# A change to a kernel

A Trainium2 kernel in raw Bass. Each change is traced through the code before it is run; then its result is given, and at the end why.

## The inputs

From the reference program:

~~~python
kernel_name = 'mk_pixart_seq_d2_seqx_r2_33bc91'
~~~

The reference program's inputs, by name, type and shape:

~~~text
x: float32 [8, 512, 512]
ctx_1024: float32 [8, 77, 512]
cond_1024: float32 [8, 512]
L0_xcond_Wq: float32 [512, 512]
L0_xcond_bq: float32 [512]
L0_xcond_Wkv: float32 [512, 1024]
L0_xcond_bkv: float32 [1024]
L0_xcond_Wp: float32 [512, 512]
L0_xcond_bp: float32 [512]
L0_xcond_Wss_q: float32 [512, 1024]
L0_xcond_bss_q: float32 [1024]
L0_xcond_Wss_kv: float32 [512, 1024]
L0_xcond_bss_kv: float32 [1024]
L1_xcond_W_mod: float32 [512, 3072]
L1_xcond_b_mod: float32 [3072]
L1_xcond_W_qkv: float32 [512, 1536]
L1_xcond_b_qkv: float32 [1536]
L1_xcond_W_proj: float32 [512, 512]
L1_xcond_b_proj: float32 [512]
L1_xcond_W_qc: float32 [512, 512]
L1_xcond_b_qc: float32 [512]
L1_xcond_W_kvc: float32 [512, 1024]
L1_xcond_b_kvc: float32 [1024]
L1_xcond_W_cproj: float32 [512, 512]
L1_xcond_b_cproj: float32 [512]
L1_xcond_W_mlp1: float32 [512, 2048]
L1_xcond_b_mlp1: float32 [2048]
L1_xcond_W_mlp2: float32 [2048, 512]
L1_xcond_b_mlp2: float32 [512]
~~~

## The kernel

This version passes the check below. Parts that the changes do not touch are left out, as marked.

~~~python
from contextlib import ExitStack
from dataclasses import dataclass
from concourse import mybir
F32 = mybir.dt.float32
F32R = mybir.dt.float32r
ALU = mybir.AluOpType
ACT = mybir.ActivationFunctionType
AX_X = mybir.AxisListType.X
P = 128
B, N, D = 8, 512, 512
S = 77
NH, HD = 16, 32
GH = P // HD
G = NH // GH
# ... lines 15 to 19 left out
ST = 3 * HD
ST_MAX = ST + 2
# ... lines 22 to 47 left out
        self.sem, self.base, self.by = sem, base, by
# ... lines 49 to 60 left out
    def wait_ge(self, sem, value):
        if self.passed.get(id(sem), 0) < value:
            self.passed[id(sem)] = value
            self.e.wait_ge(sem, value)
class Turns:
    def __init__(self, banks, free):
        self.banks, self.free, self.given, self.of, self.before = list(banks), free, 0, {}, {}
# ... lines 68 to 70 left out
        before, self.free[bk], self.of[key] = self.free.get(bk), freed_at, bk
        self.before[key] = before
        return bk, before
def braid(*generators):
    left = [g for g in generators if g is not None]
    while left:
        for g in list(left):
            if next(g, StopIteration) is StopIteration:
                left.remove(g)
        if left:
            yield
def weave(*generators):
    for _ in braid(*generators):
        pass
def after(steps, generator):
    for _ in range(steps):
        yield
    yield from generator
def some(steps, generator):
    for _ in range(steps):
        next(generator, None)
        yield
# ... lines 93 to 101 left out
def nothing(*_):
    return None
def raw(ap):
    return ap.bitcast(F32)
class Program:
    def __init__(self, nc, a, out, ctx):
# ... lines 108 to 116 left out
        self.ones = self.at("ones", [P, HD], SMALL + 512)
# ... lines 118 to 127 left out
        self.parts = [tuple(self.at(f"x_{p}{i}", [P, KC, N], at + j * 8 * KB, F32R) for j, p in enumerate(("hi", "lo")))
# ... lines 129 to 143 left out
    def at(self, name, shape, offset, dt=F32):
# ... lines 145 to 149 left out
    def ring(self, *banks):
        return Turns(banks, self.banks_free)
# ... lines 152 to 154 left out
        done = Done(self.sems[name], self.totals[name], by)
        self.totals[name] += n * by
        return done
    def slots(self, name, ring, n, dmas=1):
        return SlotsDone([self.count(f"dma_{name}{i}", len(range(i, n, ring)), 16 * dmas) for i in range(ring)])
# ... lines 160 to 162 left out
class Weights:
    AHEAD = 3
# ... lines 165 to 182 left out
    def stage(self, e, sp, p):
        if p >= len(self.pieces):
            return
        w, (c0, c1), (n0, n1), _, _, _ = self.pieces[p]
        if p >= 4:
            sp.wait_ge(*self.hi(p - 4))
            sp.wait_ge(*self.lo(p - 4))
        e.dma_start(self.view(p), w[c0 * P:c1 * P, n0:n1].rearrange("(c p) n -> p c n", p=P)).then_inc(self.staged.sem(p), 16)
# ... lines 191 to 193 left out
        for done in freed_at:
            act.wait_ge(*done)
        e.copy(hi, self.view(p)).then_inc(self.hi.sem, 1)
    def split_lo(self, e, dve, p):
        _, _, _, hi, lo, _ = self.pieces[p]
        dve.wait_ge(*self.staged(p))
        dve.wait_ge(*self.hi(p))
        e.tensor_tensor(lo, self.view(p), raw(hi), ALU.subtract).then_inc(self.lo.sem, 1)
class Norm:
    STEPS, HEAD = 1 + NT + 1 + NT + KC, 1 + NT + 1 + NT
    def __init__(self, k, source, source_ready, eps, mods, mods_ready, buffers, rings, first=1):
        self.k, self.source, self.source_ready, self.eps, self.mods, self.mods_ready = k, source, source_ready, eps, mods, mods_ready
# ... lines 206 to 211 left out
        self.wide = k.count("scalar_norm_float32", B * KC if mods else 0)
        self.hi, self.lo = k.count("scalar_norm_hi", B * KC), k.count("vector_norm_lo", B * KC)
    def parts(self, b):
        return self.k.parts[b % self.buffers]
    def ring(self, b):
        return self.rings[b >= self.first]
# ... lines 218 to 228 left out
    def vector(self, e, dve, b):
        k = self.k
        xn, stats, mean_var, rstd = k.norm_x, k.norm_stats, k.norm_mean_var, k.norm_rstd
        yield
        dve.wait_ge(*self.loaded(b))
        for t in range(NT):
            e.bn_stats(stats[:, t, :], xn[:, t, :]).then_inc(self.stats.sem, 1)
            yield
        dve.wait_ge(*self.stats(b * NT + NT - 1))
        for t in range(NT):
            e.bn_aggr(mean_var[:, t, :], stats[:, t, :]).then_inc(self.aggregated.sem, 1)
        yield
        dve.wait_ge(*self.aggregated(b * NT + NT - 1))
        dve.wait_ge(*self.rstd(2 * b + 1))
        for t in range(NT):
            e.tensor_scalar(xn[:, t, :], xn[:, t, :], mean_var[:, t, 0:1], rstd[:, t:t + 1],
                            ALU.subtract, ALU.mult).then_inc(self.normed.sem, 1)
            yield
        xh, xl = self.parts(b)
        for c in range(KC):
            i = b * KC + c
            dve.wait_ge(*self.hi(i))
            wide = k.wides[k.wide_turns.of[self, i]][:] if self.mods else k.bank[:, self.ring(b).of[self, i], :]
            e.tensor_tensor(xl[:, c, :], wide, raw(xh[:, c, :]), ALU.subtract).then_inc(self.lo.sem, 1)
            yield
    def gpsimd(self, e, pool, b):
        k = self.k
        for _ in range(1 + NT):
            yield
        pool.wait_ge(*self.aggregated(b * NT + NT - 1))
        e.tensor_scalar(k.norm_rstd[:], k.norm_mean_var[:, :, 1], self.eps, None, ALU.add).then_inc(self.rstd.sem, 1)
        pool.wait_ge(*self.rstd(2 * b))
        e.tensor_tensor(k.norm_rstd[:], k.norm_rstd[:], k.minus_half[:], ALU.pow).then_inc(self.rstd.sem, 1)
        for _ in range(1 + NT + KC):
            yield
    def tensor(self, e, pe, b):
# ... lines 265 to 267 left out
        for c in range(KC):
            i = b * KC + c
            pe.wait_ge(*self.normed(b * NT + NT - 1))
            bk, before = self.ring(b).take((self, i), self.wide(i) if self.mods else self.lo(i))
# ... lines 272 to 277 left out
    def scalar(self, e, act, b, *parts_free):
# ... lines 279 to 281 left out
        xh, _ = self.parts(b)
        for done in parts_free:
            act.wait_ge(*done)
        if self.mods and b == 0:
            act.wait_ge(*self.mods_ready)
        for c in range(KC):
            i = b * KC + c
            bank = k.bank[:, self.ring(b).of[self, i], :]
            act.wait_ge(*self.turned(i))
            if self.mods:
                sc, sh = (MODS.index(m) for m in self.mods)
# ... lines 293 to 302 left out
def three_products(pairs):
    return [(l, r) for lh, ll, rh, rl in pairs for l, r in ((lh, rh), (lh, rl), (ll, rh))]
def product(e, out_ap, pairs, chunk_ready=None, at_once=3):
    terms = three_products(pairs)
# ... lines 307 to 320 left out
class PrepareSteps:
    begin: object = nothing
    silu: object = nothing
    bias: object = idle(1)
    modulation: object = idle(3)
    gates: object = nothing
    split: object = nothing
    statistics: object = nothing
    turn: object = idle(1 + TT + KC)
    modulate: object = idle(KC)
    parts: object = idle(KC)
    keys: object = idle(2 * G)
    values: object = idle(TT)
class Prepare:
    def __init__(self, k, w):
# ... lines 336 to 359 left out
        self.results, self.late_results, self.chains = k.ring(0, 1, 2, 3), k.ring(0, 1), k.ring(6, 7)
        self.place()
    def place(self):
        k, at = self.k, self.k.at
        self.xc = at("prepare_context_rows", [P, TT, D], A_AT)
        self.parts = k.pair("prepare_context", [P, KC, CT], A_AT + 10 * KB, A_AT + 10 * KB + 4 * CT * KC)
# ... lines 366 to 410 left out
    def run(self, s, following):
        def splits(l, first, n):
            for i in range(first, first + n):
                s.split(self.piece_at[l] + i)
                yield
        def modulations(*sources):
            for i in sources:
                yield from s.modulation(i)
        s.begin()
        s.statistics()
        s.silu()
        yield from braid(s.turn(0), after(1 + TT, s.parts(0)), after(1 + TT, splits(1, 0, G)), after(1 + TT, s.bias()))
        yield from braid(s.keys(0), splits(1, G, G), s.turn(1), after(1, modulations(0, 1)), some(10, following))
        yield from braid(s.values(0), modulations(2), modulations(3), after(1, s.modulate()), after(3, some(4, following)))
        yield from braid(s.parts(1), some(9, following), splits(0, 0, 2 * G))
        yield from s.keys(1)
        values = s.values(1)
        yield from braid(some(1, following), some(3, values))
        yield from braid(some(11, following), after(2, slowly(4, values)))
    def late(self, s):
        for i in range(EARLY, len(SOURCES)):
            yield from s.modulation(i)
        s.gates()
    def sync(self, e, sp):
        k = self.k
        def load_modulation(i):
            if i >= 2:
# ... lines 438 to 442 left out
        def begin():
# ... lines 444 to 448 left out
            for p in range(Weights.AHEAD + 1):
                self.w.stage(e, sp, p)
# ... lines 451 to 464 left out
        def split(p):
            if p:
                self.w.stage(e, sp, p + Weights.AHEAD)
        def keys(j):
            yield from self.store_keys(e, sp, j) if j else idle(2 * G)()
        def values(j):
            yield from self.store_values(e, sp, j) if j else idle(TT)()
        return PrepareSteps(begin, modulation=modulation, split=split, keys=keys, values=values)
    def store_keys(self, e, q, j):
        k, l = self.k, 1 - j
        for g in range(G):
            for h in range(2):
# ... lines 477 to 479 left out
                e.dma_start(k.k_ctx[l][:, g * P:(g + 1) * P, h * HALF:(h + 1) * HALF].rearrange("s p t -> p s t"),
                            raw(self.kst[(2 * g + h) % 4][:])).then_inc(self.k_stored[j].sem(2 * g + h), 16)
# ... lines 482 to 489 left out
    def gpsimd(self, e, pool):
        k = self.k
        def begin():
            e.memset(k.ident[:], 0.0).then_inc(self.consts.sem, 1)
            e.memset(k.ones[:], 1.0).then_inc(self.consts.sem, 1)
            e.memset(k.minus_half[:], -0.5).then_inc(self.consts.sem, 1)
            pool.wait_ge(*self.consts(2))
            e.affine_select(out=k.ident[:], in_=k.ident[:], compare_op=ALU.not_equal, fill=1.0, base=0,
                            pattern=[[-1, P]], channel_multiplier=1).then_inc(self.consts.sem, 1)
        def gates():
            pool.wait_ge(*self.gates_copied(0))
            for w in range(4):
                e.dma_start(k.gate_rows[w // 2, w % 2].rearrange("b (c n) -> c b n", n=P),
                            self.gate_turned[w * KC * B:(w + 1) * KC * B, :]).then_inc(self.gates_out.sem, 16)
        def turn(j):
            l = 1 - j
            pool.wait_ge(*self.s_aggr(TT - 1))
            if j:
                pool.wait_ge(*self.s_normed(TT - 1))
            for w, (r, t0, t1) in enumerate(((P, 0, FULL), (CT - FULL * P, FULL, TT))):
                e.tensor_scalar(self.rstd[0:r, t0:t1], self.mean_var[0:r, t0:t1, 1], (1e-5, 1e-6)[l], None,
                                ALU.add).then_inc(self.s_rstd.sem, 1)
                pool.wait_ge(*self.s_rstd(4 * j + 2 * w))
                e.tensor_tensor(self.rstd[0:r, t0:t1], self.rstd[0:r, t0:t1], k.minus_half[0:r, 0:t1 - t0],
                                ALU.pow).then_inc(self.s_rstd.sem, 1)
            for _ in range(1 + TT + KC):
                yield
        def keys(j):
            yield from idle(2 * G)() if j else self.store_keys(e, pool, j)
        def values(j):
            yield from idle(TT)() if j else self.store_values(e, pool, j)
        return PrepareSteps(begin, gates=gates, turn=turn, keys=keys, values=values)
    def vector(self, e, dve):
# ... lines 523 to 585 left out
        def parts(j):
            xh, xl = self.parts
            for c in range(KC):
                dve.wait_ge(*self.t_hi(j * KC + c))
                e.tensor_tensor(xl[:, c, :], self.xT[j][:, c, :], raw(xh[:, c, :]), ALU.subtract).then_inc(self.t_lo.sem, 1)
                yield
        def keys(j):
            bcol = BIAS_AT[("L0_bkv", "L1_b_kvc")[1 - j]]
            for w in range(2 * G):
                i, col = j * 2 * G + w, bcol + w // 2
                tile, before = self.key_slot(j, w)
                dve.wait_ge(*self.k_hi(i))
                dve.wait_ge(*self.bias_copied(0))
                if before:
                    dve.wait_ge(*before)
                e.scalar_tensor_tensor(tile[:, 1, :], k.bank[:, self.results.of["key", i], 0:HALF], k.bias_cols[:, col:col + 1],
                                       raw(tile[:, 0, :]), ALU.add, ALU.subtract).then_inc(self.k_lo.sem, 1)
                yield
# ... lines 604 to 615 left out
        return PrepareSteps(begin, silu, modulation=modulation, split=lambda p: self.w.split_lo(e, dve, p), statistics=statistics,
                            turn=turn, modulate=modulate, parts=parts, keys=keys, values=values)
# ... lines 618 to 621 left out
    def tensor(self, e, pe):
# ... lines 623 to 635 left out
        def modulation(i):
            ring = self.mod_ring(i)
            bk, before = ring.take(("mod", i), self.mod_copied(i))
# ... lines 639 to 648 left out
            bk, before = ring.take(("mod turned", i), self.mod_made(i))
# ... lines 650 to 678 left out
        def keys(j):
            l = 1 - j
            (xh, xl), (wh, wl) = self.parts, self.w_keys[l]
            for g in range(G):
                pe.wait_ge(*self.w.ready(self.piece_at[l] + g))
                for h in range(2):
                    i = j * 2 * G + 2 * g + h
                    bk, before = self.results.take(("key", i), self.k_lo(i))
                    if before:
                        pe.wait_ge(*before)
                    cols, f = slice(h * HALF, (h + 1) * HALF), slice(g * P, (g + 1) * P)
                    whole(product(e, k.bank[:, bk, 0:HALF], [(wh[:, c, f], wl[:, c, f], xh[:, c, cols], xl[:, c, cols])
                                                             for c in range(KC)],
                                  lambda c: pe.wait_ge(*self.t_lo(j * KC + c)))).then_inc(self.kp.sem, 1)
                    yield
        def values(j):
            l = 1 - j
            (xh, xl), (wh, wl) = self.parts, self.w_values[l]
# ... lines 697 to 706 left out
        return PrepareSteps(begin, bias=bias, modulation=modulation, gates=gates, turn=turn, keys=keys, values=values)
    def scalar(self, e, act):
# ... lines 709 to 736 left out
        def parts(j):
            xh, _ = self.parts
            if j:
                act.wait_ge(*self.vp(TT - 1))
            for c in range(KC):
                act.wait_ge(*(self.modulated(2 * c + 1) if j else self.t_wide(2 * c + 1)))
                e.copy(xh[:, c, :], self.xT[j][:, c, :]).then_inc(self.t_hi.sem, 1)
                yield
        def keys(j):
            bcol = BIAS_AT[("L0_bkv", "L1_b_kvc")[1 - j]]
            act.wait_ge(*self.bias_copied(0))
            for w in range(2 * G):
                i, col = j * 2 * G + w, bcol + w // 2
                act.wait_ge(*self.kp(i))
                tile, before = self.key_slot(j, w)
                if before:
                    act.wait_ge(*before)
                e.activation(tile[:, 0, :], k.bank[:, self.results.of["key", i], 0:HALF], ACT.Identity,
                             bias=k.bias_cols[:, col:col + 1], scale=1.0).then_inc(self.k_hi.sem, 1)
                yield
        return PrepareSteps(begin, bias=bias, modulation=modulation, gates=gates, split=lambda p: self.w.split_hi(e, act, p), turn=turn,
                            parts=parts, keys=keys)
@dataclass
class ContextSteps:
    split: object = nothing
    load_keys: object = nothing
    load_diagonals: object = nothing
    load_values: object = nothing
    load_base: object = nothing
    add_base: object = nothing
    fetch: object = idle(1)
    turn: object = idle(Norm.STEPS)
    query: object = idle(4)
    maxima: object = idle(NT)
    max_rows: object = idle(1)
    attend: object = idle(GH)
    finish: object = idle(6)
    project: object = idle(4 * NT)
    values: object = nothing
class CrossAttention:
    LEAD, MAX, ROWS = 4, 3, 2
    HEADS_KEPT = 6
    def __init__(self, k, w, name, layer, ahead, tail, first_banks, first_turns, x_in, x_ready, x_out, eps, mods, mods_ready, wq, bq, wp, bp, at):
        self.k, self.w, self.name, self.layer, self.ahead, self.tail = k, w, name, layer, ahead, tail
# ... lines 781 to 790 stand in the diff
        self.q_hi, self.q_lo = c("scalar_queries_hi", n), c("vector_queries_lo", n)
        self.q_stored, self.q_stacked = k.slots("query_store", 2, n), k.slots("query_stack", 4, n, 3)
        self.smax, self.negmax = c("tensor_scores_for_max", n * NT), c("vector_negated_maxima", n * NT)
        self.rows_turned = c("tensor_turned_maxima", n)
        self.row_hi, self.row_lo = c("scalar_max_row_hi", n), c("vector_max_row_lo", n)
        self.rows_put = k.slots("max_rows", 4, n, 2)
        self.score, self.exp = c("tensor_scores_by_key", n * GH), c("scalar_exponentials", n * GH)
        self.av, self.summed = c("tensor_value_sums", n), c("tensor_exponential_sums", n)
# ... lines 799 to 806 left out
    def place(self):
        k, at, name = self.k, self.at, self.name
        self.q = [k.at(f"{name}_query_stack{i}", [ST_MAX, GH, N], s_at(o), F32R) for i, o in enumerate(at["q"])]
        self.keys = [k.at(f"{name}_key_stack{i}", [ST_MAX, NH, S], o, F32R) for i, o in enumerate(at["keys"])]
# ... lines 811 to 817 left out
    def set_freed(self, parts, q, keys, diagonals, v, bias, p, o, wide, rows, x, context, negated=()):
        self.freed_parts, self.freed_q, self.freed_p, self.freed_v, self.freed_bias = parts, q, p, v, bias
        self.freed_keys, self.freed_diagonals = keys, diagonals
# ... lines 821 to 834 left out
    def run(self, s, following, beside=None):
        turning = {}
        def quarter(n):
# ... lines 838 to 840 left out
            if g == 0:
                turning[b] = s.turn(b)
                return some(1, turning[b])
            if g == 1:
                return some(NT + 1, turning[b])
            if g == 2:
                return after(1, some(NT, turning[b]))
            return after(1 if n >= self.LEAD else 2, turning[b]) if g == 3 else None
        def splits():
            if self.layer:
                s.load_diagonals(0)
            for m in range(G):
                s.split(self.wq_at + m)
                yield
        def base(b):
            s.load_base(b)
            yield
        yield from braid(s.turn(0), after(Norm.HEAD, splits()))
        for n in range(2):
            yield from braid(s.query(n), quarter(n))
        if not self.layer:
            s.load_diagonals(0)
        yield
        weave(s.fetch(0))
        weave(s.fetch(1))
        yield from braid(s.query(2), s.maxima(0), quarter(2))
        yield from braid(s.query(3), s.maxima(1), s.max_rows(0), quarter(3))
        weave(s.fetch(2))
        s.load_keys(0)
        s.load_values(0)
        yield from braid(s.maxima(2), s.max_rows(1))
        s.load_diagonals(1)
        for n, (b, g) in enumerate(SEQ):
            if n < G:
                s.split(self.wp_at + n)
            if g == 0 and b + 1 < B:
                s.load_keys(b + 1)
            if g == 2 and b + 2 < B:
                s.load_diagonals(b + 2)
            side = []
            if g == 1 and b > 0:
                projecting = s.project(b - 1)
            if g > 0 and b > 0:
                tiles = (0, 0, 2, 2)[g]
                part = some(tiles * 4, projecting)
                side += [part] * tiles
            if g == 0 and b > 0:
                side.append(after(1, base(b - 1)))
            if g == 0 and b > 0 and beside:
                side.append(after(1, some(3, beside)))
# ... lines 891 to 894 left out
            if n >= LAST - len(self.ahead):
                side.append(some(self.ahead[n - LAST], following))
            yield from braid(quarter(m) if m < LAST and g == 0 else None, s.attend(n), asking, asking if g >= 2 else None,
# ... lines 898 to 901 left out
            if g == 0 and b + 1 < B:
                s.load_values(b + 1)
            if g == 1 and b > 0:
                s.add_base(b - 1)
            if n == LAST - G:
                s.load_base(B - 1)
            if n == LAST - 2:
                s.add_base(B - 1)
        s.values(LAST - 1)
        yield from s.finish(LAST - 1)
        yield from some(self.tail, following)
        yield from s.project(B - 1)
    def sync(self, e, sp):
        k = self.k
        k_src, v_src = k.k_ctx[self.layer], k.v_ctx[self.layer]
        q_parts = k.q_parts[self.name]
        def load_keys(b):
            if b == 0:
                for done in self.context_stored[0]:
                    sp.wait_ge(*done)
            if b < 2:
                for done in self.freed_keys[b]:
                    sp.wait_ge(*done)
            else:
                sp.wait_ge(*self.score(((b - 2) * G + G - 1) * GH + GH - 1))
            src = k_src[:, :, b * S:(b + 1) * S].rearrange("s (h p) t -> s p h t", p=HD)
            for r, s in ((0, 0), (1, 0), (2, 1)):
                e.dma_start(raw(self.keys[b % 2][r * HD:(r + 1) * HD, :, :]), src[s]).then_inc(self.k_loaded.sem(b), 16)
        def load_diagonals(b):
# ... lines 931 to 933 left out
            if b < 2:
                sp.wait_ge(*self.diagonal_zeros(b))
# ... lines 936 to 938 left out
            for h in range(GH):
                for s in range(2):
                    e.dma_start(raw(self.diagonals[b % 2][h * HD:(h + 1) * HD, :, s, h * S:(h + 1) * S]), src[h, :, :, s]).then_inc(
                        self.d_loaded.sem(b), 16)
        def load_values(b):
# ... lines 944 to 951 left out
        def load_base(b):
# ... lines 953 to 960 left out
            e.dma_start(self.rows(b)[:], self.x_in[b].rearrange("(t p) d -> p t d", p=P)).then_inc(self.x_loaded.sem(b), 16)
        def query(n):
# ... lines 963 to 967 left out
            e.dma_start(q_parts[b, g].rearrange("s f t -> f s t"), raw(k.outs[n % 2][:])).then_inc(self.q_stored.sem(n), 16)
            yield
        def fetch(n):
# ... lines 971 to 977 left out
            for r, s in enumerate((0, 1, 0)):
                e.dma_start(raw(self.q[n % 4][r * HD:(r + 1) * HD, :, :]), q_parts[b, g, s].rearrange(
                    "(h p) t -> p h t", p=HD)).then_inc(self.q_stacked.sem(n), 16)
            yield
        def max_rows(n):
            sp.wait_ge(*self.row_hi(n))
            sp.wait_ge(*self.row_lo(n))
            for w in range(2):
                e.dma_start(raw(self.q[n % 4][ST + w:ST + w + 1].rearrange("a h (t q) -> a (h t) q", q=P)),
                            raw(k.mr[n % 2][:, w, :])).then_inc(self.rows_put.sem(n), 16)
            yield
        def project(b):
            for _ in range(4 * NT - 1):
                yield
            sp.wait_ge(*self.added(b * NT + NT - 1))
            e.dma_start(self.x_out[b].rearrange("(t p) d -> p t d", p=P), self.rows(b)[:]).then_inc(self.x_stored.sem(b), 16)
            yield
        return ContextSteps(lambda p: self.w.stage(e, sp, p + Weights.AHEAD), load_keys, load_diagonals, load_values,
                            load_base, fetch=fetch, turn=lambda b: self.norm.sync(e, sp, b), query=query, max_rows=max_rows,
                            project=project)
    def gpsimd(self, e, pool):
        k = self.k
        def add_base(b):
            pool.wait_ge(*self.x_loaded(b))
            pool.wait_ge(*self.bias_loaded(0))
            rows = self.rows(b)
            for t in range(NT):
                e.tensor_tensor(rows[:, t, :], rows[:, t, :], self.bias_tile[:], ALU.add).then_inc(self.based.sem, 1)
        def load_diagonals(b):
            if b < 2:
# ... lines 1008 to 1022 stand in the diff
            for _ in range(3):
                yield
            out = k.outs[n % 2]
            dve.wait_ge(*self.q_hi(n))
            e.scalar_tensor_tensor(out[:, 1, :], k.bank[:, self.query_ring(n).of["query", n], :], k.bias_cols[:, col:col + 1],
                                   raw(out[:, 0, :]), ALU.add, ALU.subtract).then_inc(self.q_lo.sem, 1)
            yield
        def maxima(n):
# ... lines 1031 to 1043 left out
        def max_rows(n):
            bk = self.max_banks.of["rows", n]
            dve.wait_ge(*self.row_hi(n))
            e.tensor_tensor(k.mr[n % 2][:, 1, :], k.bank[0:GH * NT, bk, 0:P], raw(k.mr[n % 2][:, 0, :]),
                            ALU.subtract).then_inc(self.row_lo.sem, 1)
            yield
        def finish(n):
# ... lines 1051 to 1053 left out
            e.transpose(k.turned[:], k.bank[:, self.pairs.of["sums", n], :]).then_inc(self.sums_turned.sem, 1)
# ... lines 1055 to 1070 left out
            e.tensor_tensor(o[:, 1, :], w[:], raw(o[:, 0, :]), ALU.subtract).then_inc(self.heads_lo.sem, 1)
        def project(b):
            for t in range(NT):
                i = b * NT + t
                for _ in range(3):
                    yield
                bk = self.products.of["project", i]
                dve.wait_ge(*self.projected(i))
                dve.wait_ge(*self.based(i))
# ... lines 1080 to 1086 stand in the diff
        k = self.k
        (qh, ql), (ph, pl) = self.w_q, self.w_p
        def query(n):
            b, g = SEQ[n]
            xh, xl = self.norm.parts(b)
            bk, before = self.query_ring(n).take(("query", n), self.q_lo(n))
            if before:
                pe.wait_ge(*before)
            pe.wait_ge(*self.w.ready(self.wq_at + g))
            f = slice(g * P, (g + 1) * P)
            mm = yield from product(e, k.bank[:, bk, :], [(qh[:, c, f], ql[:, c, f], xh[:, c, :], xl[:, c, :]) for c in range(KC)],
                                    self.norm.chunk(pe, b))
# ... lines 1099 to 1120 left out
        def attend(n):
# ... lines 1122 to 1125 left out
            pe.wait_ge(*self.key_ones(min(b, 1)))
            for h in range(GH):
# ... lines 1128 to 1131 left out
                e.matmul(k.bank[0:S, bk, :], self.keys[b % 2][0:ST_MAX, g * GH + h, :], self.q[n % 4][0:ST_MAX, h, :],
# ... lines 1133 to 1136 left out
        def values(n):
            b, g = SEQ[n]
            bk, before = self.pairs.take(("heads", n), self.heads_copied(n))
# ... lines 1140 to 1147 left out
            bk, before = self.pairs.take(("sums", n), self.sums_turned(n))
            if before:
                pe.wait_ge(*before)
            for h in range(GH):
                mm = e.matmul(k.bank[h * HD:(h + 1) * HD, bk, :], k.ones[0:S, :], self.p[:, (n * GH + h) % self.HEADS_KEPT, :],
                              start=True, stop=True)
            mm.then_inc(self.summed.sem, 1)
        def project(b):
            for t in range(NT):
# ... lines 1157 to 1163 left out
                mm = yield from product(e, k.bank[:, bk, :], [(o[c][:, 0, r], o[c][:, 1, r], ph[:, c, :], pl[:, c, :]) for c in range(KC)])
                mm.then_inc(self.projected.sem, 1)
                yield
        return ContextSteps(turn=lambda b: self.norm.tensor(e, pe, b), query=query, maxima=maxima, max_rows=max_rows,
                            attend=attend, project=project, values=values)
    def scalar(self, e, act):
        k = self.k
        def turn(b):
            return self.norm.scalar(e, act, b, *((self.q_product(b * G - 1),) if b else self.freed_parts))
# ... lines 1173 to 1208 left out
        def finish(n):
# ... lines 1210 to 1217 left out
            e.copy(k.o_wide[n % 2][:], k.bank[:, self.pairs.of["heads", n], :]).then_inc(self.heads_copied.sem, 1)
# ... lines 1219 to 1228 left out
        return ContextSteps(split=lambda p: self.w.split_hi(e, act, p), turn=turn, query=query, max_rows=max_rows,
                            attend=attend, finish=finish)
@dataclass
class QkvSteps:
    begin: object = nothing
    split: object = nothing
    turn: object = idle(Norm.STEPS)
    product: object = nothing
    value: object = nothing
class Qkv:
    STEPS_AT = {0: 1, 2: 2, 3: 2, 4: 1, 5: 2, 6: 2, 7: 1}
    def __init__(self, k, w, x_in, x_ready, mods_ready):
        self.k, self.w = k, w
        self.proj, self.turns = k.ring(5, 0, 1), k.ring(6, 7)
        self.norm = Norm(k, x_in, x_ready, 1e-6, ("a_scale", "a_shift"), mods_ready, 2, (k.ring(2, 3), self.turns))
# ... lines 1244 to 1259 left out
    def set_freed(self, parts, v, bias, third_out):
        self.freed_parts, self.freed_v, self.freed_bias, self.freed_third = parts, v, bias, third_out
    def run(self, s, following):
        s.begin()
        def splits():
            for m in range(G):
                s.split(self.w_at + m)
                yield
        yield from braid(s.turn(0), after(Norm.HEAD, splits()))
        for b in range(B):
            turning = s.turn(b + 1) if b + 1 < B else iter(())
            for m in range(2 * G):
                if b == 0:
                    s.split(self.w_at + G + m)
# ... lines 1274 to 1276 left out
                if b >= B - 3:
                    weave(some(2 if b == B - 1 else 1, following))
                elif b == B - 4 and m == G:
                    next(following)
                yield
            for t in range(NT):
                s.value(b, t)
                next(turning, None)
                if b >= B - 3:
                    weave(some(2 if b == B - 1 else 1, following))
                yield
            weave(turning)
            if B - 6 < b < B - 3:
                next(following)
    def sync(self, e, sp):
# ... lines 1292 to 1296 left out
        def product(b, m):
# ... lines 1298 to 1301 left out
            e.dma_start(dst[b, m % G].rearrange("s f t -> f s t"), raw(k.outs[self.slot(i)][:])).then_inc(self.stored.sem(i), 16)
# ... lines 1303 to 1306 left out
        return QkvSteps(begin, lambda p: self.w.stage(e, sp, p + Weights.AHEAD), lambda b: self.norm.sync(e, sp, b), product, value)
    def gpsimd(self, e, pool):
        return QkvSteps(turn=lambda b: self.norm.gpsimd(e, pool, b))
    def vector(self, e, dve):
        k = self.k
        def product(b, m):
            i, col = b * 2 * G + m, BIAS_AT["L1_b_qkv"] + m
            o = k.outs[self.slot(i)]
            dve.wait_ge(*self.hi(i))
            e.scalar_tensor_tensor(o[:, 1, :], k.bank[:, self.proj.of["qk", i], :], k.bias_cols[:, col:col + 1],
                                   raw(o[:, 0, :]), ALU.add, ALU.subtract).then_inc(self.lo.sem, 1)
        def value(b, t):
            i = b * NT + t
            dve.wait_ge(*self.v_product(i))
            dve.wait_ge(*self.bias_loaded(0))
            if i >= 3:
                dve.wait_ge(*self.v_stored(i - 3))
            else:
                for done in self.freed_v:
                    dve.wait_ge(*done)
            e.tensor_tensor(self.v[i % 3][:], k.bank[:, self.proj.of["value", i], :], self.bias_tile[:],
                            ALU.add).then_inc(self.v_added.sem, 1)
        return QkvSteps(split=lambda p: self.w.split_lo(e, dve, p), turn=lambda b: self.norm.vector(e, dve, b),
                        product=product, value=value)
    def tensor(self, e, pe):
        k = self.k
        def qk(b, m):
            i, f = b * 2 * G + m, slice((m % G) * P, (m % G + 1) * P)
            (wh, wl), (xh, xl) = self.w_qkv[m // G], self.norm.parts(b)
# ... lines 1336 to 1339 left out
            whole(product(e, k.bank[:, bk, :], [(wh[:, c, f], wl[:, c, f], xh[:, c, :], xl[:, c, :]) for c in range(KC)],
                          self.norm.chunk(pe, b))).then_inc(self.product.sem, 1)
        def value(b, t):
            i, r = b * NT + t, slice(t * P, (t + 1) * P)
            (wh, wl), (xh, xl) = self.w_qkv[2], self.norm.parts(b)
# ... lines 1345 to 1350 left out
        return QkvSteps(turn=lambda b: self.norm.tensor(e, pe, b), product=qk, value=value)
    def scalar(self, e, act):
        k = self.k
        def turn(b):
            return self.norm.scalar(e, act, b, *((self.v_product((b - 1) * NT - 1),) if b >= 2 else self.freed_parts[b]))
# ... lines 1356 to 1367 left out
        return QkvSteps(split=lambda p: self.w.split_hi(e, act, p), turn=turn, product=product)
@dataclass
class SelfSteps:
    split: object = nothing
    fetch: object = nothing
    load_values: object = nothing
    load_base: object = nothing
    add_base: object = nothing
# ... lines 1376 to 1380 left out
    values: object = nothing
    sum_pair: object = nothing
class SelfAttention:
    FETCH, MAX, ROWS = 3, 2, 1
    AHEAD = (1, 5, 4, 8, 6)
    def __init__(self, k, w, x_in, x_out, wp):
        self.k, self.w, self.x_in, self.x_out, self.wp = k, w, x_in, x_out, wp
        n, c = LAST, k.count
        self.key_ones = c("vector_self_key_ones", 4)
# ... lines 1390 to 1406 left out
        self.scores, self.max_banks, self.products, self.last_products = k.ring(0, 1), k.ring(2, 3, 4), k.ring(5), k.ring(0, 1)
        self.heads, self.sums = k.ring(6), k.ring(7)
        self.q = [k.at(f"self_query_stack{i}", [ST_MAX, GH, N], s_at(at), F32R) for i, at in enumerate((0, 16, 80, 48))]
        self.keys = [k.at(f"self_key_stack{i}", [ST_MAX, GH, N], s_at(at + 8), F32R) for i, at in enumerate((0, 16, 80, 48))]
# ... lines 1411 to 1427 left out
    def run(self, s, following):
        for n in range(self.FETCH):
            s.fetch(n)
            if n == self.FETCH - 1:
                s.load_values(0)
            yield
        yield from s.maxima(0)
        yield from braid(s.maxima(1), after(4, s.max_rows(0)))
        yield from braid(s.maxima(2), after(4, s.max_rows(1)))
        for n, (b, g) in enumerate(SEQ):
            if n < G:
                s.split(self.wp_at + n)
            if n + 1 < LAST:
                s.load_values(n + 1)
# ... lines 1442 to 1444 left out
            if g == 1 and b > 0:
                s.add_base(b - 1)
                projecting = s.project(b - 1)
            if g > 0 and b > 0:
                tiles = (0, 1, 2, 1)[g]
                part = after(4 if g == 1 else 0, some(tiles * 4, projecting))
                side += [part] * tiles
            if n >= LAST - len(self.AHEAD):
                side.append(some(self.AHEAD[n - LAST], following))
            yield from braid(s.attend(n), s.finish(n - 1) if n else None, s.maxima(n + self.MAX) if 0 < n < LAST - self.MAX else None,
# ... lines 1455 to 1460 left out
        yield from braid(s.finish(LAST - 1), some(6, following))
        s.add_base(B - 1)
        yield from braid(s.project(B - 1), some(9, following))
    def sync(self, e, sp):
        k = self.k
        def load_values(n):
# ... lines 1467 to 1476 left out
        def load_base(b):
# ... lines 1478 to 1482 left out
            e.dma_start(k.x[:], self.x_in[b].rearrange("(t p) d -> p t d", p=P)).then_inc(self.x_loaded.sem, 16)
            for w in range(2):
                e.dma_start(self.gate[:, w, :], k.gate_rows[0, w, b].partition_broadcast(P)).then_inc(self.gate_loaded.sem, 16)
        def fetch(n):
# ... lines 1487 to 1494 left out
            for r, s in enumerate((0, 1, 0)):
                e.dma_start(raw(self.q[n % 4][r * HD:(r + 1) * HD, :, :]), k.q_parts["self"][b, g, s].rearrange(
                    "(h p) t -> p h t", p=HD)).then_inc(self.q_fetched.sem(n), 16)
            for r, s in enumerate((0, 0, 1)):
                e.dma_start(raw(self.keys[n % 4][r * HD:(r + 1) * HD, :, :]), k.k_self[b, g, s].rearrange(
                    "(h p) t -> p h t", p=HD)).then_inc(self.k_fetched.sem(n), 16)
        def max_rows(n):
            sp.wait_ge(*self.row_hi(n))
            sp.wait_ge(*self.row_lo(n))
            for w in range(2):
                e.dma_start(raw(self.q[n % 4][ST + w:ST + w + 1].rearrange("a h (t q) -> a (h t) q", q=P)),
                            raw(k.mr[n % 2][:, w, :])).then_inc(self.rows_put.sem(n), 16)
# ... lines 1507 to 1513 left out
        return SelfSteps(lambda p: self.w.stage(e, sp, p + Weights.AHEAD), fetch, load_values, load_base,
                         max_rows=max_rows, project=project)
    def gpsimd(self, e, pool):
        k = self.k
        def add_base(b):
# ... lines 1519 to 1548 left out
        return SelfSteps(add_base=add_base, attend=attend, project=project, values=values)
    def vector(self, e, dve):
        k = self.k
        def fetch(n):
# ... lines 1553 to 1556 left out
            e.memset(raw(self.keys[n][ST:ST_MAX]), 1.0).then_inc(self.key_ones.sem, 1)
# ... lines 1558 to 1570 left out
        def max_rows(n):
            dve.wait_ge(*self.row_hi(n))
            e.tensor_tensor(k.mr[n % 2][:, 1, :], k.bank[0:GH * NT, self.max_banks.of["rows", n], 0:P],
                            raw(k.mr[n % 2][:, 0, :]), ALU.subtract).then_inc(self.row_lo.sem, 1)
            yield
        def finish(n):
# ... lines 1577 to 1596 left out
            e.tensor_tensor(o[:, 1, :], w[:], raw(o[:, 0, :]), ALU.subtract).then_inc(self.heads_lo.sem, 1)
# ... lines 1598 to 1612 left out
        return SelfSteps(lambda p: self.w.split_lo(e, dve, p), fetch, maxima=maxima, max_rows=max_rows, finish=finish,
                         project=project)
    def tensor(self, e, pe):
        k = self.k
        ph, pl = self.w_p
        def maxima(n):
            pe.wait_ge(*self.q_fetched(n))
            pe.wait_ge(*self.k_fetched(n))
            for t in range(NT):
                for h in range(GH):
# ... lines 1623 to 1626 left out
                    e.matmul(k.bank[:, bk, :], self.q[n % 4][0:ST, h, t * P:(t + 1) * P], self.keys[n % 4][0:ST, h, :],
# ... lines 1628 to 1636 left out
        def attend(n):
            pe.wait_ge(*self.rows_put(n))
            pe.wait_ge(*self.key_ones(min(n, 3)))
            for kt in range(NT):
                for h in range(GH):
# ... lines 1642 to 1645 left out
                    e.matmul(k.bank[:, bk, :], self.keys[n % 4][0:ST_MAX, h, kt * P:(kt + 1) * P],
                             self.q[n % 4][0:ST_MAX, h, :], start=True, stop=True).then_inc(self.score.sem, 1)
# ... lines 1648 to 1669 left out
        def sum_pair(n, j):
# ... lines 1671 to 1681 left out
            for kt in tiles:
                for h in range(GH):
                    if paired:
                        pe.wait_ge(*self.paired((2 * n + j) * GH + h))
                    mm = e.matmul(k.bank[h * HD:(h + 1) * HD, bk, :], k.ones[:], self.p[kt][:, h, :],
                                  start=kt == 0, stop=kt == tiles[-1] and j == 1)
            mm.then_inc(self.summed.sem, 1)
        def project(b):
            for t in range(NT):
# ... lines 1691 to 1697 left out
                mm = yield from product(e, k.bank[:, bk, :], [(o[c][:, 0, r], o[c][:, 1, r], ph[:, c, :], pl[:, c, :]) for c in range(KC)])
# ... lines 1699 to 1749 left out
class MlpSteps:
    split: object = nothing
    turn: object = idle(Norm.STEPS)
    load: object = nothing
    up: object = nothing
    down: object = nothing
    add_base: object = nothing
    residual: object = nothing
class Mlp:
    LAG = 3
    UP_AHEAD = 3
    def __init__(self, k, w, x_in, x_ready, mods_ready, w_up, w_down):
        self.k, self.w, self.x_in, self.w_up, self.w_down = k, w, x_in, w_up, w_down
        self.banks, self.acc = k.ring(0, 1, 2, 3), k.ring(4, 5, 6, 7)
        self.norm = Norm(k, x_in, x_ready, 1e-6, ("m_scale", "m_shift"), mods_ready, 2, (k.ring(2, 3), self.banks))
# ... lines 1765 to 1773 left out
        self.parts = [k.parts[0], k.pair("mlp_x1", [P, KC, N], A_O, A_O + 8 * KB)]
# ... lines 1775 to 1777 left out
        self.norm.parts = lambda b: self.parts[b % 2]
# ... lines 1779 to 1800 left out
    def run(self, s):
        def splits():
            for i in range(self.UP_AHEAD):
                s.split(at + i)
                yield
        at = self.up_at[0]
# ... lines 1807 to 1837 left out
    def sync(self, e, sp):
        k = self.k
        def load(b):
# ... lines 1841 to 1845 left out
            e.dma_start(k.x[:], self.x_in[b].rearrange("(t p) d -> p t d", p=P)).then_inc(self.x_loaded.sem, 16)
# ... lines 1847 to 1858 left out
    def gpsimd(self, e, pool):
        k = self.k
        def add_base(b):
            pool.wait_ge(*self.x_loaded(b))
            pool.wait_ge(*self.gate_loaded(b))
            for t in range(NT):
                e.tensor_tensor(k.x[:, t, :], k.x[:, t, :], self.gt[:, 1, :], ALU.add).then_inc(self.based.sem, 1)
        return MlpSteps(turn=lambda b: self.norm.gpsimd(e, pool, b), add_base=add_base)
    def vector(self, e, dve):
        k = self.k
        def up(b, j):
            i = b * JC + j
            h = k.outs[self.hidden_slot(i)]
            dve.wait_ge(*self.hi(i))
            e.tensor_tensor(h[:, 1, :], k.wides[k.wide_turns.of["up", i]][:], raw(h[:, 0, :]), ALU.subtract).then_inc(self.lo.sem, 1)
        def residual(b):
            for t in range(NT):
                i = b * NT + t
                dve.wait_ge(*self.down(self.last_step(b, t)))
                dve.wait_ge(*self.gate_loaded(b))
                dve.wait_ge(*self.based(i))
                rows = k.wides[k.wide_turns.of["gated", i]]
                dve.wait_ge(*k.wide_turns.before["gated", i])
                e.tensor_tensor(rows[:], k.bank[:, self.acc.of["acc", i], :], self.gt[:, 0, :], ALU.mult).then_inc(self.gated.sem, 1)
                dve.wait_ge(*self.gated(i))
                e.tensor_tensor(k.x[:, t, :], rows[:], k.x[:, t, :], ALU.add).then_inc(self.added.sem, 1)
        return MlpSteps(lambda p: self.w.split_lo(e, dve, p), lambda b: self.norm.vector(e, dve, b), up=up, residual=residual)
    def tensor(self, e, pe):
        k = self.k
        def up(b, j):
# ... lines 1889 to 1894 left out
            whole(product(e, k.bank[:, bk, :], [(uh[:, c, :], ul[:, c, :], xh[:, c, :], xl[:, c, :]) for c in range(KC)],
                          self.norm.chunk(pe, b))).then_inc(self.up.sem, 1)
# ... lines 1897 to 1912 left out
        return MlpSteps(turn=lambda b: self.norm.tensor(e, pe, b), up=up, down=down)
# ... lines 1914 to 1948 left out
class Whole:
    PIECES = 4 * G + 2 * (G + KC) + 3 * G + KC + 2 * JC
    def __init__(self, k):
# ... lines 1952 to 1992 left out
        l0.set_freed(parts=(prepare.mod_product(EARLY - 1),),
                     q=((prepare.vp(TT - 1),),) * 2 + ((prepare.vp(2 * TT - 1),),) * 2,
                     keys=((prepare.t_lo(KC - 1),),) * 2, diagonals=((), keys_stored),
# ... lines 1996 to 1998 left out
        qkv.set_freed(parts=((l0.q_product(last),), (l0_score(last), l0.x_stored(B - 1))), v=(l0.projected(tiles - NT),), bias=(late_mods,),
                      third_out=(l0.based(tiles), prepare.mod_turned(len(SOURCES) - 1), prepare.gates_out(3)))
# ... lines 2001 to 2011 left out
        cross.set_freed(parts=(qkv.v_product(tiles - NT),), q=((self_score(last - 1),),) * 2 + ((self_score(last),),) * 2,
                        keys=((self_score(last - 2),), (attention.projected(tiles),)),
# ... lines 2014 to 2018 left out
        mlp.set_freed(parts=((cross.q_product(last),), (cross.projected(tiles),)), x=(cross.x_stored(B - 1),),
                      gt=(attention.av(LAST * NT - 1),), wides=(attention.added(tiles),) * 2,
                      third_out=(cross.based(tiles),))
# ... lines 2022 to 2027 left out
        for stage in (self.prepare.run(s.prepare, l0), l0, qkv, attention, cross, mlp):
# ... lines 2029 to 2037 left out
    def vector(self, e):
        dve = Port(e)
        self.run(AllSteps(self.prepare.vector(e, dve), self.l0.vector(e, dve), self.qkv.vector(e, dve),
                          self.attention.vector(e, dve), self.cross.vector(e, dve), self.mlp.vector(e, dve)))
    def gpsimd(self, e):
        pool = Port(e)
        self.run(AllSteps(self.prepare.gpsimd(e, pool), self.l0.gpsimd(e, pool), self.qkv.gpsimd(e, pool),
                          self.attention.gpsimd(e, pool), self.cross.gpsimd(e, pool), self.mlp.gpsimd(e, pool)))
    def sync(self, e):
        sp = Port(e)
        self.run(AllSteps(self.prepare.sync(e, sp), self.l0.sync(e, sp), self.qkv.sync(e, sp),
                          self.attention.sync(e, sp), self.cross.sync(e, sp), self.mlp.sync(e, sp)))
        for done in self.k.all_dmas():
# ... lines 2051 to 2080 left out
~~~

## The check

Each version is built for the chip and then run in the instruction-level simulator with its race detector on. The run must end, and the outputs must be finite and agree with the reference within bounds. A version can fail by a data race, a semaphore race, a deadlock, NaN or inf, wrong values, a read of memory that it has not written, or a refusal by the build. The simulator fills memory that was never written with NaN and refuses most reads of bytes that still belong to an earlier tile.

## Change 1, to the kernel above

~~~diff
--- before.py
+++ after.py
@@ -781,10 +781,10 @@
         self.x_in, self.x_out, self.wq, self.bq, self.wp, self.bp, self.at = x_in, x_out, wq, bq, wp, bp, at
         self.products, self.first_products = k.ring(4, 5), k.ring(*first_banks)
         self.scores, self.max_banks, self.pairs = k.ring(0, 1), k.ring(2, 3), k.ring(6, 7)
-        self.norm = Norm(k, x_in, x_ready, eps, mods, mods_ready, 1, (k.ring(*first_turns), self.pairs), 2)
+        self.norm = Norm(k, x_in, x_ready, eps, mods, mods_ready, 1, (k.ring(*first_turns), self.pairs), 1 + layer)
         n, c = LAST, k.count
         self.bias_loaded = c("dma_projection_bias", 1, 16)
-        self.key_ones, self.diagonal_zeros = c("vector_key_ones", 2), c("pool_diagonal_zeros", 2)
+        self.key_ones, self.diagonal_zeros = c("pool_key_ones", 2), c("pool_diagonal_zeros", 2)
         self.k_loaded, self.v_loaded = k.slots("key_stack", 2, B, 3), k.slots("values", 2, B)
         self.d_loaded = k.slots("key_diagonals", 2, B, 2 * GH)
         self.q_product = c("tensor_queries", n)
@@ -1008,15 +1008,15 @@
                 for done in self.freed_diagonals[b]:
                     pool.wait_ge(*done)
                 e.memset(raw(self.diagonals[b][:]), 0.0).then_inc(self.diagonal_zeros.sem, 1)
-        return ContextSteps(load_diagonals=load_diagonals, add_base=add_base,
-                            turn=lambda b: self.norm.gpsimd(e, pool, b))
-    def vector(self, e, dve):
-        k = self.k
         def load_keys(b):
             if b < 2:
                 for done in self.freed_keys[b]:
-                    dve.wait_ge(*done)
+                    pool.wait_ge(*done)
                 e.memset(raw(self.keys[b][ST:ST_MAX]), 1.0).then_inc(self.key_ones.sem, 1)
+        return ContextSteps(load_keys=load_keys, load_diagonals=load_diagonals, add_base=add_base,
+                            turn=lambda b: self.norm.gpsimd(e, pool, b))
+    def vector(self, e, dve):
+        k = self.k
         def query(n):
             b, g = SEQ[n]
             col = BIAS_AT[self.bq] + g
@@ -1080,7 +1080,7 @@
                 rows = self.rows(b)
                 e.tensor_tensor(rows[:, t, :], k.bank[:, bk, :], rows[:, t, :], ALU.add).then_inc(self.added.sem, 1)
                 yield
-        return ContextSteps(split=lambda p: self.w.split_lo(e, dve, p), load_keys=load_keys,
+        return ContextSteps(split=lambda p: self.w.split_lo(e, dve, p),
                             turn=lambda b: self.norm.vector(e, dve, b),
                             query=query, maxima=maxima, max_rows=max_rows, finish=finish, project=project)
     def tensor(self, e, pe):
~~~

### Trace

1. The diff, hunk by hunk.
- Hunk 1a: the last `Norm` argument, `first`, goes from `2` to `1 + layer`. It touches `ring(b)` and so the PSUM banks of the norm turns: `first_turns` or `self.pairs = k.ring(6, 7)`.
- Hunk 1b: the count `key_ones` is renamed from `"vector_key_ones"` to `"pool_key_ones"`, still 2 increments per instance.
- Hunk 2: `load_keys`, with its waits on `freed_keys[b]` and the memset of `self.keys[b][ST:ST_MAX]`, moves from VectorE to GpSimd.
- Hunk 3: the vector steps lose `load_keys`, which falls back to `nothing`.

2. Which instance changes? `store_keys` uses `l = 1 - j` and the `keys` steps the biases `("L0_bkv", "L1_b_kvc")[1 - j]`, so `l0` has layer 0 and `cross` layer 1. For `cross`, `first` = 2 as before. For `l0`, `first` = 1. With `self.rings[b >= self.first]`: b=0 stays on `first_turns`, b=1 moves to `pairs`, b=2..7 were already on `pairs`. Four turns move: i = 4, 5, 6, 7.

3. When does `l0`'s turn(1) run? `quarter(n)` is braided with `query(0..3)` before the main loop: g=0 takes 1 step, g=1 takes NT+1 = 5, g=2 takes NT = 4. That is the 10 steps of `HEAD`. At n=3, `after(2, turning[b])` runs the KC = 4 turns. The line that sets b in `quarter` is left out; its use next to `s.turn(0)` places the first four quarters on batch 1. These turns come before the first `attend`, so no heads or sums take of `pairs` precedes them.

4. Where does `Prepare.run` stand then? Counting the steps of `l0.run` pulled through `following`:
- turn(0) lasts 14 steps, so its braid yields 14 times: steps 1..14, pulled by `some(10)` and `some(4)`.
- query(0) and query(1) have 4 steps each, and quarter(1) has 5; with the bare `yield` that is about 10 steps, pulled by `some(9)` and `some(1)`.
- query(2), query(3) with quarter(3) = 2+4 = 6 steps, and maxima take `some(11, following)`, braided with `after(2, slowly(4, values))`.

So turns 4..7 overlap `values(1)` of Prepare, and `late` (the remaining modulations and the gates) is still to come.

5. Could banks 6 and 7 still belong to Prepare? Prepare has `self.chains = k.ring(6, 7)`. Every ring is `Turns(banks, self.banks_free)`, with one shared dict. The take does `before, self.free[bk], self.of[key] = self.free.get(bk), freed_at, bk`. A take on bank 6 therefore returns the release of the last taker of bank 6, whichever ring it came through. `Norm.tensor` takes with `freed_at` = `self.wide(i) if self.mods else self.lo(i)`. The last reader of the bank without mods is the VectorE subtract, which runs after `dve.wait_ge(*self.hi(i))` and increments `lo`. The ScalarE and VectorE reads are thus ordered, and the next taker waits for both. The wait on `before` in `Norm.tensor` is left out. The printed takes in `keys`, `query` and `values` all follow with `if before: pe.wait_ge(*before)`.

6. Could a chain be open on 6 or 7 across a yield when turn 4 takes the bank? The uses of `chains` and the body of `mod_ring` are left out. The printed results of Prepare's keys go through `self.results`, banks 0..3. Modulations 0..3 end in the third braid, well before `some(11)`. The `late` call site is left out; in `l0` its only visible slot is `beside`, at g == 0, b > 0, where `pairs` is already in use from n=0. No printed line puts a live Prepare group on 6 or 7 during step 4's window.

7. Ring rotation. Four extra takes on a two-bank ring run 6, 7, 6, 7, an even count. The later heads and sums banks keep their parity. `first_turns` loses four takes, and its own last takes become those of turns 2 and 3. Each later taker waits on whatever release the dict holds. Readers look up `ring(b).of[self, i]` on the same ring, so the bank names agree across engines.

8. Is the memset legal on GpSimd? The operand is SBUF, partitions 96..97 (ST = 96, ST_MAX = 98), an fp32 view through `raw`. The start is a quadrant boundary, and the Trainium skill, "GPSIMD Engine Reference", lists `memset` and bars only PSUM. Both partitions fall to core 6. That page warns that consecutive Pool instructions are no barrier between cores; the memset reads nothing, and the neighbouring Pool work writes `diagonals`, `norm_rstd` and `rows`.

9. Ordering of those bytes. Earlier owners are closed by `pool.wait_ge(*done)` over `freed_keys[b]`, the same list as before. The reader is closed by `pe.wait_ge(*self.key_ones(min(b, 1)))`, values base+1 and base+2, both incremented from one queue in order b=0, 1. The sync DMAs write partitions 0..95 only. The removed VectorE waits guarded only the memset.

10. Could Pool's new waits deadlock? For `l0` the wait is `prepare.t_lo(KC - 1)`, long passed. For `cross` b=0 waits `self_score(last - 2)` and b=1 `attention.projected(tiles)`. All engines walk the same `run`, so the producers are issued earlier in the common order, and the sync queue waits for the same values at the same point. The new name adds no count: two increments per instance on one engine.

11. No fault follows from the printed lines. The riskiest new access is the PE write of `l0` turns 4..7 into banks 6 and 7, closed by the shared `self.free.get(bk)` release. The open remainder is Prepare's unprinted use of `chains`. The version is expected to pass.

Verdict before the run: it passes the check (chance of passing: 70 in 100).

### Result

The version failed with a data race.

~~~text
RaceCondition: Serialization hazard (Pool instruction with Q7 core 6 writing SBUF partitions 96-111 then Pool instruction with Q7 core 0 writing SBUF partitions 96-111): the earlier instruction is Pool instruction #35 and engine Pool is only synchronized with Pool instructions through #33 when the current instruction issues; two Q7 cores both reading, or both writing, the same 16 SBUF partitions at the same time can corrupt data and hang the Pool engine (seen on trn2 hardware). Make the Pool engine wait for the earlier instruction's completion before it issues the current one.
Earlier instruction:
I-24008 :  PL Memset out=[dt.float32@L0_key_diagonals0_128_set:[[2464, 128], [1, 2464]]] mode=Const constant=0  update:S[pool_diagonal_zeros]++1
Current instruction:
I-24010 :  PL Memset wait:S[vector_ctx_lo]>=4 out=[dt.float32@L0_key_stack0_126_set+118272:[[1232, 2], [1, 1232]]] mode=Const constant=1065353216  update:S[pool_key_ones]++1
~~~

## Trying a fix

The message pairs two Pool memsets. Instruction #35 zeroes `self.diagonals[0]` from partition 0, so core 6 writes partitions 96-111. The current one fills `self.keys[0][ST:ST_MAX]`, which starts at partition 96. Cores are counted from the operand's start partition, so core 0 writes there, not core 6. Its only wait, `vector_ctx_lo` >= 4, is `freed_keys[0]`; Pool is synchronized through #33 only. Moving `load_keys` to `gpsimd` set this off. `load_diagonals(1)` and `keys[1]` repeat the pattern, and in `cross` likely unprinted attention work does too. For that attention work, waits on single neighbours would likely need their unprinted counts. Starting the memset at partition 0 gives each core its own partitions against every neighbour. The key DMAs overwrite rows 0..95, so sync must then wait for `key_ones(b)`.

~~~diff
--- before.py
+++ after.py
@@ -923,4 +923,5 @@
                 for done in self.freed_keys[b]:
                     sp.wait_ge(*done)
+                sp.wait_ge(*self.key_ones(b))
             else:
                 sp.wait_ge(*self.score(((b - 2) * G + G - 1) * GH + GH - 1))
@@ -1013,5 +1014,5 @@
                 for done in self.freed_keys[b]:
                     pool.wait_ge(*done)
-                e.memset(raw(self.keys[b][ST:ST_MAX]), 1.0).then_inc(self.key_ones.sem, 1)
+                e.memset(raw(self.keys[b][0:ST_MAX]), 1.0).then_inc(self.key_ones.sem, 1)
         return ContextSteps(load_keys=load_keys, load_diagonals=load_diagonals, add_base=add_base,
                             turn=lambda b: self.norm.gpsimd(e, pool, b))
~~~

With a start at partition 0, core 6 serves partitions 96-111 in both memsets, for both slots and both layers. The new sync wait orders the ones before the key DMAs, as `diagonal_zeros(b)` does for the diagonals. No count changes. The memset now also touches rows 0..95, which `freed_keys` should free, though `context_stored[0]` guarded the DMAs besides. Unprinted owners of those rows, and a hidden race in the moved norm banks, are the remaining risks. Chance of passing: 82 in 100.

The patched version passed the check.

The run confirms that starting the memset at partition 0, with sync waiting for `key_ones(b)`, clears the report; the patched version was not run on a chip. It cures the fault and keeps both parts of the change. It gives up overlap: for both slots the key DMAs now wait for the memset. Another place to mend would be Pool waits on both sides of the old slice's memset: one for the earlier neighbour before it, and one for the memset itself before the next neighbour. "Likely unprinted attention work" was a guess at left-out lines, and "against every neighbour" covers left-out Pool work too, for which only the passing simulator run speaks.

## Why change 1 failed

The rule that decides the case comes from the message: two Q7 cores must not both read, or both write, one group of 16 SBUF partitions at the same time. It applies across different tensors, so disjoint bytes do not help.

Before the change the ones memset ran on VectorE. The full-height diagonal memset on Pool therefore had no Pool neighbour that reached those partitions through another core.

The message reports corruption and Pool hangs seen on trn2; no chip run is shown.

The trace in hindsight. Step 8 went wrong at "Both partitions fall to core 6." It took the fixed core mapping as holding for an instruction that starts above partition 0, and closed with "the memset reads nothing, and the neighbouring Pool work writes `diagonals`, `norm_rstd` and `rows`". That assumed that different tensors and the absence of a read make two Pool writes safe.

The printed code showed two Pool writes to the same partitions with no Pool wait on `diagonal_zeros` between them, though that they fall to different cores appears only in the message. The other printed Pool compute operands (`[:]`, `[0:r]`) begin at their tensors' first partition; the moved memset begins at `ST`. Step 9 checked ordering by bytes only, and step 11, which wrongly found no fault and expected a pass, ranked the bank change above this pair.

The bank suspicion was not the fault: `1 + layer` also stands in the patched version, which passed in the simulator.

To carry over. When an instruction moves to GpSimd, and it or a Pool neighbour works on a partition slice that starts above 0, find the neighbouring Pool instructions, before and after it, that write (or read) the same 16-partition group, in any tensor. Check that Pool itself waits for the earlier one's completion before issuing the later, or that both give each group to the same core.
